# Graph transformer layer and second attention layer over 64 masked graphs

A Trainium2 kernel in raw Bass, and a series of changes to it. Each change is traced through the code, then its result is given.

The 64 graphs are worked in 17 groups, two graphs in the first and last group and four in every other, and a pair of graphs is the unit of attention. Each engine runs its own program, and a turn of the loop serves several groups at once: `gp` gets its norm, projections and scores, `ga` its attention output, `gb` its MLP and second layer, and `gc` its output norm. The tensor engine writes the eight PSUM tensors `bank[0]` to `bank[7]`, which the Scalar and Vector engines empty. From group 2 on, the softmax weights in `p_s` are scaled by `rsum` on GpSimd, transposed in 32 by 32 blocks on the Vector engine and rearranged through the DRAM tensor `parked`. The engines are ordered against one another by semaphores, most of whose awaited counts are worked out from the group, pair and head indices.

## The inputs

The reference program's inputs, by name, type and shape:

~~~text
x: float32 [64, 128, 256]
adj: int32 [64, 128, 128]
L0_gnn_ln1_g: float32 [256]
L0_gnn_ln1_b: float32 [256]
L0_gnn_ln2_g: float32 [256]
L0_gnn_ln2_b: float32 [256]
L0_gnn_wq: float32 [256, 256]
L0_gnn_bq: float32 [256]
L0_gnn_wk: float32 [256, 256]
L0_gnn_bk: float32 [256]
L0_gnn_wv: float32 [256, 256]
L0_gnn_bv: float32 [256]
L0_gnn_wo: float32 [256, 256]
L0_gnn_bo: float32 [256]
L0_gnn_w1: float32 [256, 1024]
L0_gnn_b1: float32 [1024]
L0_gnn_w2: float32 [1024, 256]
L0_gnn_b2: float32 [256]
L1_gnn_Wq: float32 [256, 256]
L1_gnn_Wk: float32 [256, 256]
L1_gnn_Wv: float32 [256, 256]
L1_gnn_Wo: float32 [256, 256]
L1_gnn_bo: float32 [256]
L1_gnn_gamma: float32 [256]
L1_gnn_beta: float32 [256]
~~~

## The kernel

This version passes the check below. Parts that the changes do not touch are left out, as marked.

~~~python
import concourse.bass as bass
from concourse import mybir
from contextlib import ExitStack
GRAPHS, NODES, D = 64, 128, 256
HEADS = 8
HD = D // HEADS
HIDDEN = 4 * D
PER = 4
GROUPS = GRAPHS // PER + 1
TOK = PER * NODES
KT = D // 128
HT = HIDDEN // 128
HPT = 128 // HD
WARM = 10
EPS = 1e-5
SCALE0 = 1.0 / float(HD) ** 0.5
SCALE1 = 1.0 / float(D) ** 0.5
MASKED = -1.0e30
SPLIT = {n: i + 1 for i, n in enumerate(("wk", "wq", "wv", "w1", "w2", "qk1", "vo1"))}
UP_PARTS = ((0, 4), (4, 6), (6, 8))
ALL = slice(None)
def size(g):
    return 2 if isinstance(g, int) and g in (0, GROUPS - 1) else PER
def pairs(g):
    return range(size(g) // 2)
def graph0(g):
    return 0 if isinstance(g, int) and g == 0 else PER * g - 2
def pair0(g):
    return 0 if isinstance(g, int) and g == 0 else 2 * g - 1
def ln0(g):
    return 0 if isinstance(g, int) and g == 0 else 13 * g - 6
def ln_end(g):
    return ln0(g) + 3 * size(g) + 1
def is_last(g):
    return isinstance(g, int) and g == GROUPS - 1
# ... lines 36 to 39 left out
def build(nc, x, adj, ln1_g, ln1_b, ln2_g, ln2_b, wq, bq, wk, bk, wv, bv, wo, bo, w1, b1, w2, b2,
          wq1, wk1, wv1, wo1, bo1, gamma, beta, out):
    f32, f32r, i32 = mybir.dt.float32, mybir.dt.float32r, mybir.dt.int32
    ALU, ACT = mybir.AluOpType, mybir.ActivationFunctionType
# ... lines 44 to 49 left out
    with ExitStack() as ctx:
        def sb(name, shape, dt=f32):
            return ctx.enter_context(nc.sbuf_tensor(name, shape, dt))
        def sem(name):
            return ctx.enter_context(nc.semaphore(name))
# ... lines 55 to 64 left out
        COLS = sum(k for _, _, k in vectors)
# ... lines 66 to 113 left out
        parked = nc.dram_tensor("parked", (2, HPT, NODES // 32, 32, NODES // 32, NODES), f32).ap()
        def by_blocks(g):
            return not (isinstance(g, int) and g < 2)
        def pT_part(g, q, r, place):
            t = pT_of[q]
            return t[:, r, :, 32 * place:32 * place + 32] if by_blocks(g) else t[:, r, place, :]
        def blocks_done(g, q, r):
            return 4 * (pair0(g) - pair0(2) + q) + r + 1
        avT_of = ([a[:, :, :] for a in avT], [h[:, 0, :].rearrange("p (h n) -> p h n", h=4) for h in n2T])
        def home(n, g):
            return (own if is_last(g) else usual)[n]
# ... lines 125 to 140 left out
        bank = [ctx.enter_context(nc.psum_tensor(f"bank{i}", [128, 512], f32)) for i in range(8)]
# ... lines 142 to 186 left out
        act_nxT = sem("act_nxT")
        act_k, act_q, act_v = sem("act_k"), sem("act_q"), sem("act_v")
        act_p, act_pT = sem("act_p"), sem("act_pT")
        act_attn, act_wo, dve_wo = sem("act_attn"), sem("act_wo"), sem("dve_wo")
        act_n2T = sem("act_n2T")
        act_h, act_h_hi = sem("act_h"), sem("act_h_hi")
        act_x2T, act_x2T_hi = sem("act_x2T"), sem("act_x2T_hi")
        act_t, act_vo = sem("act_t"), sem("act_vo")
        act_p1, act_p1T = sem("act_p1"), sem("act_p1T")
        ln_dve = {n: sem(f"ln{n}_dve") for n in (1, 2, 3)}
        dve_nxT = sem("dve_nxT")
        dve_s, dve_r, dve_p = sem("dve_s"), sem("dve_r"), sem("dve_p")
        pool_p = sem("pool_p")
        dve_blocks = sem("dve_blocks")
        park_store, park_load = [sem(f"park_store{q}") for q in range(2)], [sem(f"park_load{q}") for q in range(2)]
        dve_pT, dve_attn, dve_x1 = sem("dve_pT"), sem("dve_attn"), sem("dve_x1")
        dve_n2T = sem("dve_n2T")
        dve_h = sem("dve_h")
        dve_x2 = sem("dve_x2")
        dve_x2T = sem("dve_x2T")
        dve_t, dve_vo = sem("dve_t"), sem("dve_vo")
        dve_s1, dve_r1 = sem("dve_s1"), sem("dve_r1")
        dve_y = sem("dve_y")
        dve_out = sem("dve_out")
        end_dve, end_pool = sem("end_dve"), sem("end_pool")
# ... lines 212 to 220 left out
        END = ((GROUPS - 2, 0), (GROUPS - 2, 1), (GROUPS - 1, 0))
        block = ctx.enter_context(nc.Block())
        @block.sync
        def _(sp):
            def load_x(g):
                if not (isinstance(g, int) and g <= 1):
                    sp.wait_ge(ln_dve[1], ln0(g))
                    sp.wait_ge(pool_xbo, g)
                sp.dma_start(xs[:, 0:size(g), :], group_of(x, "n d", g)).then_inc(x_load, 16)
            def load_adj(g):
                sp.wait_ge(pool_bias, g)
                sp.dma_start(adj_i[:, 0:size(g), :], group_of(adj, "n k", g)).then_inc(adj_load, 16)
            def load_weight(n, dst, src):
                sp.dma_start(dst, src.rearrange("(t p) n -> p t n", p=128)).then_inc(w_load[n], 16)
            def store(g):
                sp.wait_ge(pool_out, 2 * g + 2)
                sp.dma_start(group_of(out, "n d", g), y[:, 0:size(g), :]).then_inc(out_store, 16)
            def store_blocks(g, q):
                sp.wait_ge(dve_blocks, blocks_done(g, q, HPT - 1))
                for a in range(NODES // 32):
                    sp.dma_start(parked[q].rearrange("r b j a x -> j (r b) a x")[:, :, a, :],
                                 pT[32 * a:32 * a + 32, :, :, :].rearrange("p r b x -> p (r b) x")).then_inc(park_store[q], 16)
# ... lines 243 to 247 left out
            def load_row(dst, src, signal):
                sp.dma_start(dst[:, :], src.rearrange("(a d) -> a d", a=1).to_broadcast([128, D])).then_inc(signal, 16)
            sp.dma_start(x_bo[:, 0:2, :], group_of(x, "n d", 0)).then_inc(x0_load, 16)
            load_weight("wk", raw["wk"], wk)
# ... lines 252 to 259 left out
            for t in range(KT):
                sp.dma_start(w1_raw[t], w1[128 * t:128 * t + 128]).then_inc(w_load["w1"], 16)
            for n, src in (("wq1", wq1), ("wk1", wk1), ("wv1", wv1), ("wo1", wo1)):
                sp.dma_start(raw[n], src.rearrange("(t p) n -> p t n", p=128)).then_inc(w_load["l1"], 16)
            load_adj(1)
            for i in range(2):
                load_weight("w2", w2_raw[i], w2[HIDDEN // 2 * i:HIDDEN // 2 * (i + 1)])
            for dst, src in row_loads:
                load_row(dst, src, row_load)
            load_adj(2)
            load_x(2)
            load_adj(3)
            load_x(3)
            store_blocks(2, 0)
            store_blocks(2, 1)
            for q in range(2):
                load_blocks(2, q)
            def turn(gp, gc):
                if not is_last(gp):
                    load_adj(gp + 1)
                store(gc)
                store_blocks(gp, 0)
                if not is_last(gp):
                    load_x(gp + 1)
                    store_blocks(gp, 1)
                for q in pairs(gp):
                    load_blocks(gp, q)
# ... lines 287 to 301 left out
        def _(pe):
# ... lines 303 to 310 left out
            def nodes(b):
                return slice(128 * b, 128 * b + 128)
# ... lines 313 to 444 left out
            def p_transpose(g, q):
                for r in range(HPT):
                    pe.wait_ge(dve_p, 4 * (pair0(g) + q) + r + 1)
                    for place in range(4):
                        last = tr(bank[r][:, nodes(place)], p_s[:, r, place, :], ident[:, :])
                    last.then_inc(pe_pT, 1)
            def attend(g, q):
                if by_blocks(g):
                    pe.wait_ge(park_load[q], 16 * g - 16)
                    if not is_last(g):
                        pe.wait_ge(dve_h, HT * g - HT + 7 + q)
                else:
                    pe.wait_ge(act_pT, 2 * (pair0(g) + q) + 2)
                    pe.wait_ge(dve_pT, 2 * (pair0(g) + q) + 2)
                pe.wait_ge(act_v, pair0(g) + q + 1)
                for place in range(4):
                    b, t = 2 * q + place // 2, place % 2
                    for r in range(HPT):
                        last = mm(bank[at("av", g)[q]][HD * r:HD * r + HD, nodes(place)], v[:, b, HPT * t + r, :],
                                  pT_part(g, q, r, place), start=True, stop=True, tile_position=(0, HD * r))
                last.then_inc(pe_av, 1)
            def out_project(g, q):
                if isinstance(g, int) and g == 0:
                    pe.wait_ge(dve_wo, 1)
                pe.wait_ge(dve_attn, pair0(g) + q + 1)
                for b in range(2):
                    for t in range(KT):
                        last = mm3(bank[at("wo", g)[q]][:, row(b)], both(avT_of[q], ALL, 2 * b + t), both(wo_p, ALL, t),
                                   t == 0, t == KT - 1)
                last.then_inc(pe_wo, 1)
# ... lines 475 to 484 left out
            def mlp_up(g, j, A):
# ... lines 486 to 495 left out
                elif j == 2:
                    pe.wait_ge(dve_y, graph0(g) - 2 if not isinstance(g, int) or g > 1 else graph0(g))
                elif j == 3:
                    pe.wait_ge(dve_y, graph0(g))
                    if isinstance(g, int) and g == 1:
                        pe.wait_ge(act_v, pair0(g + 2))
# ... lines 502 to 547 left out
            def scores1(g):
# ... lines 549 to 554 left out
                last.then_inc(pe_s1, 1)
            def vo_project(g, q, P):
                if isinstance(g, int) and g == 0:
                    pe.wait_ge(dve_lo, SPLIT["vo1"])
                if P and q == 0:
                    pe.wait_ge(act_v, pair0(g + 2) + 1)
                if P and q == 1:
                    pe.wait_ge(dve_x1, pair0(g + 1) + size(g + 1) // 2)
                for b in (2 * q, 2 * q + 1):
                    for t in range(KT):
                        last = mm3(bank[at("vo", g)[q]][:, row(b)], both(home("x2T", g), ALL, t, nodes(b)), both(vo1_p, ALL, t),
                                   t == 0, t == KT - 1)
                last.then_inc(pe_vo, 1)
            def p1_transpose(g):
                if isinstance(g, int) and g == GROUPS - 2:
                    pe.wait_ge(dve_vo, g)
                elif not (is_last(g) or isinstance(g, int) and g == 0):
                    pe.wait_ge(act_vo, g + 1)
                for b in range(size(g)):
                    pe.wait_ge(act_p1, graph0(g) + b + 1)
                    last = tr(bank[at("p1", g)][:, nodes(b)], home("p1", g)[:, b, :], ident[:, :])
                last.then_inc(pe_p1T, 1)
            def attend1(g, q):
                if q == 0:
                    pe.wait_ge(act_p1T, g + 1)
                for b in (2 * q, 2 * q + 1):
                    last = mm(av1_place(g, b), home("p1T", g)[:, b, :], home("vo", g)[:, b, :], start=True, stop=True)
                    if is_last(g):
                        last.then_inc(pe_av1, 1)
                if not is_last(g):
                    last.then_inc(pe_av1, 1)
            def attend1_pairs(g):
# ... lines 587 to 589 left out
                for q in pairs(g):
                    attend1(g, q)
            def turn(gp, ga, gb):
                for j in range(6):
                    mlp_up(gb, j, True)
                norm_transpose(gp)
                mlp_up(gb, 6, True)
                mlp_up(gb, 7, True)
                project_k(gp, 0)
                project_k(gp, 1)
                project_q(gp, 0)
                project_q(gp, 1)
                attend(ga, 0)
                attend(ga, 1)
                scores(gp, 0)
                mlp_down(gb, 0)
                mlp_down(gb, 1, (0,))
                if size(gp) > 2:
                    scores(gp, 1)
                mlp_down(gb, 1, (1,))
                out_project(ga, 0)
                x2_transpose(gb)
                out_project(ga, 1)
                project_v(gp, 0)
                t_project(gb)
                vo_project(gb, 0, True)
                scores1(gb)
                vo_project(gb, 1, True)
                n2_transpose(ga, True)
                p1_transpose(gb)
                if size(gp) > 2:
                    project_v(gp, 1)
                pe.wait_ge(act_vo, gb + 1)
                attend1(gb, 0)
                pe.wait_ge(dve_vo, gb)
                if size(gp) > 2:
                    pe.wait_ge(act_v, pair0(gp) + 2)
                attend1(gb, 1)
# ... lines 628 to 664 left out
            def second_turn():
                for j in range(HT):
                    mlp_up(1, j, True)
                scores(2, 1)
                mlp_down(1, 0)
                mlp_down(1, 1)
                norm_transpose(3)
                project_k(3, 0)
                project_k(3, 1)
                x2_transpose(1)
                project_q(3, 0)
                project_q(3, 1)
                t_project(1)
                attend(2, 0)
                attend(2, 1)
                scores(3, 0)
                out_project(2, 0)
                out_project(2, 1)
                project_v(3, 0)
                scores1(1)
                vo_project(1, 0, True)
                vo_project(1, 1, True)
                scores(3, 1)
                n2_transpose(2, True)
                p1_transpose(1)
                project_v(3, 1)
                pe.wait_ge(act_vo, 2)
                attend1(1, 0)
                pe.wait_ge(dve_vo, 1)
                pe.wait_ge(act_v, pair0(3) + 2)
                attend1(1, 1)
# ... lines 696 to 774 left out
        def _(act):
# ... lines 776 to 778 left out
            def identity(dst, src, **kw):
                return run(dst, src, ACT.Identity, **kw)
            def high(n, w, gain=None):
                act.wait_ge(w_load[n], 16)
                for t in range(KT):
# ... lines 784 to 822 left out
            def exps(g, q, r):
                act.wait_ge(dve_s, 4 * (pair0(g) + q) + r + 1)
                if by_blocks(g):
                    if q == 1:
                        act.wait_ge(dve_blocks, blocks_done(g, 0, r))
                    elif r == 0:
                        act.wait_ge(pe_av, pair0(g))
# ... lines 830 to 870 left out
            def last_x2T(g):
# ... lines 872 to 874 left out
                for t in range(KT):
                    act.wait_ge(dve_x2T, 2 * g + t + 1)
                    identity(home("x2T_f", g)[:, t, toks(g)], bank[at("x2", g)[t]][:, toks(g)]).then_inc(act_x2T, 1)
            def t_copy(g):
                act.wait_ge(pe_t, 2 * g + 1)
                run(home("tT", g)[:, 0, toks(g)], bank[at("t", g)[0]][:, toks(g)], ACT.Identity).then_inc(act_t, 1)
            def exps1(g):
                act.wait_ge(dve_s1, g + 1)
                act.wait_ge(dve_r1, g)
                for b in range(size(g)):
                    p = home("p1", g)[:, b, :]
                    run(p, p, ACT.Exp, scale=-1.0, bias=neg_max1[:, b:b + 1],
                        accum_out=sum1[:, b:b + 1]).then_inc(act_p1, 1)
            def vo_copy(g, q=0):
                act.wait_ge(pe_vo, pair0(g) + q + 1)
                run(home("vo", g)[:, of_pair(q), :], bank[at("vo", g)[q]][:, :].rearrange("p (b d) -> p b d", b=2), ACT.Identity).then_inc(act_vo, 1)
# ... lines 891 to 894 left out
            def turn(gp, ga, gb):
                whole = size(gp) > 2
                run(probe[:, :], minus_half[:, 0:1], ACT.Gelu)
                for j in range(5):
                    gelu(gb, j)
                nxT_copy(gp)
                for j in range(5, HT):
                    gelu(gb, j)
                k_copy(gp, 0)
                k_copy(gp, 1)
                run(probe[:, :], minus_half[:, 0:1], ACT.Exp)
                q_copy(gp, 0)
                q_copy(gp, 1)
                attn_high(ga, 0)
                attn_high(ga, 1)
                for r in range(HPT):
                    exps(gp, 0, r)
                if whole:
                    exps(gp, 1, 0)
                    exps(gp, 1, 1)
                for t in range(KT):
                    x2T_copy(gb, (t,))
                    x2T_high(gb, (t,))
                if whole:
                    exps(gp, 1, 2)
                    exps(gp, 1, 3)
                v_copy(gp, 0)
                t_copy(gb)
                vo_copy(gb)
                exps1(gb)
                n2T_copy(ga)
                p1T_copy(gb)
                if whole:
                    v_copy(gp, 1)
# ... lines 929 to 965 left out
            def second_turn():
                run(probe[:, :], minus_half[:, 0:1], ACT.Gelu)
                for j in range(HT):
                    gelu(1, j)
                run(probe[:, :], minus_half[:, 0:1], ACT.Exp)
                for r in range(HPT):
                    exps(2, 1, r)
                nxT_copy(3)
                k_copy(3, 0)
                k_copy(3, 1)
                for t in range(KT):
                    x2T_copy(1, (t,))
                    x2T_high(1, (t,))
                q_copy(3, 0)
                q_copy(3, 1)
                t_copy(1)
                attn_high(2, 0)
                attn_high(2, 1)
                exps(3, 0, 0)
                exps(3, 0, 1)
                exps(3, 0, 2)
                v_copy(3, 0)
                exps(3, 0, 3)
                vo_copy(1)
                exps1(1)
                exps(3, 1, 0)
                n2T_copy(2)
                p1T_copy(1)
                exps(3, 1, 1)
                v_copy(3, 1)
                exps(3, 1, 2)
                exps(3, 1, 3)
# ... lines 998 to 1068 left out
        def _(dve):
            V = nc.vector
            V.memset(minus_half[:, :], -0.5).then_inc(dve_half, 1)
            def low(dst, src, hi, gain=None):
                if gain is None:
                    return V.tensor_tensor(dst, src, hi.bitcast(f32), ALU.subtract)
                return V.scalar_tensor_tensor(out=dst, in0=src, scalar=gain, in1=hi.bitcast(f32),
                                              op0=ALU.mult, op1=ALU.subtract)
            def shifts_kq():
# ... lines 1078 to 1080 left out
                dve.wait_ge(dve_shift, 3)
                V.tensor_scalar(cols["bq"], cols["bq"], SCALE0, None, ALU.mult).then_inc(dve_shift, 1)
            def shift_v():
                dve.wait_ge(pe_shift, 2)
                V.tensor_tensor(cols["bv"], bank[5][:, 0:KT], cols["bv"], ALU.add).then_inc(dve_shift, 1)
                dve.wait_ge(dve_shift, 5)
                dve.wait_ge(dve_lo, SPLIT["wq"])
                V.tensor_copy(bv_cols, cols["bv"][:, :, None].to_broadcast([128, KT, 128])).then_inc(dve_shift, 1)
            def shift_bo():
                dve.wait_ge(pe_shift, 3)
# ... lines 1091 to 1119 left out
            def sums(n, g, src, graphs):
                for b in graphs:
                    V.bn_stats(ln_of(n, g)["stats"][:, b, :], src[:, b, :]).then_inc(ln_dve[n], 1)
            def moments(n, g):
                t, s, k = ln_of(n, g), ln_dve[n], size(g)
                dve.wait_ge(s, ln0(g) + k)
                dve.sem_inc(stand_dve, 1)
                for b in range(k):
                    V.bn_aggr(t["mv"][:, b, :], t["stats"][:, b, :]).then_inc(s, 1)
                dve.wait_ge(s, ln0(g) + 2 * k)
                dve.wait_ge(ln_pool[n], g)
                V.tensor_scalar(t["ve"][:, 0:k], t["mv"][:, 0:k, 1], EPS, None, ALU.add).then_inc(s, 1)
            def normed(n, g, src, dst):
                t, s = ln_of(n, g), ln_dve[n]
                dve.wait_ge(ln_pool[n], g + 1)
                dve.sem_inc(stand_dve, 1)
                for b in range(size(g)):
                    V.tensor_scalar(dst[:, b, :], src[:, b, :], t["mv"][:, b, 0:1], t["rstd"][:, b:b + 1],
                                    ALU.subtract, ALU.mult).then_inc(s, 1)
            def x_of(g):
                return x_bo if isinstance(g, int) and g == 0 else xs
            def sums1(g):
                if isinstance(g, int) and g == 0:
                    dve.wait_ge(x0_load, 16)
                else:
                    dve.wait_ge(x_load, 16 * g)
                sums(1, g, x_of(g), range(size(g)))
            def norm1(g):
                if not (isinstance(g, int) and g < 2):
                    dve.wait_ge(pe_n2T, 2 * g - 2)
                normed(1, g, x_of(g), nx)
            def nxT_low(g):
                for t in range(KT):
                    dve.wait_ge(act_nxT, 2 * g + t + 1)
                    low(nxT[1][:, t, toks(g)], bank[at("nx", g)[t]][:, toks(g)], nxT[0][:, t, toks(g)]).then_inc(dve_nxT, 1)
            def biased(g, q, r):
                dve.wait_ge(pe_s, pair0(g) + q + 1)
                if q == 0 and r == 0:
                    dve.wait_ge(pool_bias, g + 1)
                    if not by_blocks(g):
                        dve.wait_ge(pe_av, pair0(g))
                dve.sem_inc(stand_dve, 1)
                for place in range(4):
                    scored = bank[r][:, NODES * place:NODES * place + NODES]
                    last = V.tensor_tensor_reduce(
                        scored if by_blocks(g) else p_s[:, r, place, :], scored,
                        bias0[:, 2 * q + place // 2, :], -1.0, -3.0 * MASKED, ALU.add, ALU.min, neg_max[:, r, place:place + 1])
                last.then_inc(dve_s, 1)
            def inverse(g, q, r):
                dve.wait_ge(act_p, 4 * (pair0(g) + q) + r + 1)
                V.reciprocal(rsum[:, r, :], psum[:, r, :]).then_inc(dve_r, 1)
            def divided(g, q, r):
                count = 4 * (pair0(g) + q) + r + 1
                inverse(g, q, r)
                dve.wait_ge(dve_r, count)
                V.tensor_tensor(p_s[:, r, :, :], bank[r][:, :].rearrange("p (h n) -> p h n", h=4),
                                rsum[:, r, :, None].to_broadcast([128, 4, NODES]), ALU.mult).then_inc(dve_p, 1)
            def blocks(g, q, r):
                dve.wait_ge(pool_p, blocks_done(g, q, r))
                if r == 0:
                    if q == 0:
                        dve.wait_ge(pe_av, pair0(g) - 1)
                    else:
                        dve.wait_ge(park_store[0], 64 * g - 64)
                V.transpose(pT[:, r, :, :].rearrange("p b (l i) -> p l b i", l=4),
                            p_s[:, r, :, :].rearrange("p l (b j) -> p l b j", j=32)).then_inc(dve_blocks, 1)
            def pT_copy(g, q, r):
                dve.wait_ge(pe_pT, 4 * (pair0(g) + q) + r + 1)
                V.tensor_copy(pT_of[q][:, r, :, :], bank[r][:, :].rearrange("p (h n) -> p h n", h=4)).then_inc(dve_pT, 1)
            def low_wo():
                dve.wait_ge(act_wo, 1)
                low(wo_p[1][:, :, :], raw["wo"], wo_p[0][:, :, :]).then_inc(dve_wo, 1)
            def attn_low(g, q):
                dve.wait_ge(act_attn, pair0(g) + q + 1)
                low(avT_of[q][1], bank[at("av", g)[q]][:, :].rearrange("p (h n) -> p h n", h=4),
                    avT_of[q][0]).then_inc(dve_attn, 1)
            def residual1(g, q, B):
                dve.wait_ge(pe_wo, pair0(g) + q + 1)
                if q == 0:
                    dve.wait_ge(pool_xbo, g + 1)
                    if B:
                        dve.wait_ge(pool_x1b, g)
                V.tensor_tensor(x1[:, of_pair(q), :], bank[at("wo", g)[q]][:, :].rearrange("p (b d) -> p b d", b=2),
                                x_bo[:, of_pair(q), :], ALU.add).then_inc(dve_x1, 1)
            def sums2(g, q):
                dve.wait_ge(dve_x1, pair0(g) + q + 1)
                dve.sem_inc(stand_dve, 1)
                sums(2, g, x1, (2 * q, 2 * q + 1))
            def norm2(g):
                normed(2, g, x1, nx)
            def n2T_low(g):
                for t in range(KT):
                    dve.wait_ge(act_n2T, 2 * g + t + 1)
                    low(n2T[1][:, t, toks(g)], bank[at("n2", g)[t]][:, toks(g)], n2T[0][:, t, toks(g)]).then_inc(dve_n2T, 1)
            def h_low(g, i):
                j = hidden(g, i)
                dve.wait_ge(act_h_hi, HT * g + i + 1)
                low(hT[1][:, j, toks(g)], up_place(g, j), hT[0][:, j, toks(g)]).then_inc(dve_h, 1)
            def last_residual2(g, b):
# ... lines 1219 to 1221 left out
                V.tensor_tensor(home("x2", g)[:, b, :], bank[at("down", g)[b]][:, 0:D], x1_b2[:, b, :], ALU.add).then_inc(dve_x2, 1)
            def residual2(g, q):
                dve.wait_ge(pe_down, pair0(g) + q + 1)
                if q == 0:
                    dve.wait_ge(pool_x1b, g + 1)
                    dve.wait_ge(dve_y, graph0(g))
                V.tensor_tensor(home("x2", g)[:, of_pair(q), :], bank[at("down", g)[q]][:, :].rearrange("p (b d) -> p b d", b=2),
                                x1_b2[:, of_pair(q), :], ALU.add).then_inc(dve_x2, 1)
            def x2T_low(g):
                for t in range(KT):
                    dve.wait_ge(act_x2T_hi, 2 * g + t + 1)
                    x_p = home("x2T", g)
                    low(x_p[1][:, t, toks(g)], bank[at("x2", g)[t]][:, toks(g)], x_p[0][:, t, toks(g)]).then_inc(dve_x2T, 1)
            def t_copy(g):
                dve.wait_ge(pe_t, 2 * g + 2)
                V.tensor_copy(home("tT", g)[:, 1, toks(g)], bank[at("t", g)[1]][:, toks(g)]).then_inc(dve_t, 1)
            def biased1(g):
                dve.wait_ge(pe_s1, g + 1)
                dve.wait_ge(pool_pen1, g + 1)
                dve.sem_inc(stand_dve, 1)
                for b in range(size(g)):
                    last = V.tensor_tensor_reduce(home("p1", g)[:, b, :], bank[at("s1", g)][:, NODES * b:NODES * b + NODES],
                                                  pen1[:, b, :], -1.0, -3.0 * MASKED, ALU.add, ALU.min, neg_max1[:, b:b + 1])
                last.then_inc(dve_s1, 1)
            def vo_copy(g, q=1):
                dve.wait_ge(pe_vo, pair0(g) + q + 1)
                V.tensor_copy(vo[:, of_pair(q), :], bank[at("vo", g)[q]][:, :].rearrange("p (b d) -> p b d", b=2)).then_inc(dve_vo, 1)
            def inverse_sums1(g):
                dve.wait_ge(act_p1, graph0(g) + size(g))
                V.reciprocal(rsum1[:, 0:size(g)], sum1[:, 0:size(g)]).then_inc(dve_r1, 1)
            def residual3(g, q):
                if q == 0:
                    dve.wait_ge(dve_r1, g + 1)
                    dve.wait_ge(pool_x2b, g + 1)
                    if not is_last(g):
                        dve.wait_ge(out_store, 16 * g)
                if not is_last(g):
                    dve.wait_ge(pe_av1, pair0(g) + q + 1)
                for b in (2 * q, 2 * q + 1):
                    if is_last(g):
                        dve.wait_ge(pe_av1, pair0(g) + b + 1)
                    V.scalar_tensor_tensor(out=home("y", g)[:, b, :], in0=av1_place(g, b),
                                           scalar=rsum1[:, b:b + 1], in1=home("x2", g)[:, b, :],
                                           op0=ALU.mult, op1=ALU.add).then_inc(dve_y, 1)
            def sums3(g):
                dve.wait_ge(dve_y, graph0(g) + size(g))
                dve.sem_inc(stand_dve, 1)
                sums(3, g, home("y", g), range(size(g)))
            def norm3(g):
                normed(3, g, home("y", g), home("y", g))
            def end_sums(u):
                g, q = END[u]
                dve.wait_ge(dve_y, graph0(g) + 2 * q + 2)
                dve.sem_inc(stand_dve, 1)
                for b in (2 * q, 2 * q + 1):
                    V.bn_stats(ln_of(3, g)["stats"][:, b, :], home("y", g)[:, b, :]).then_inc(end_dve, 1)
            def end_moments(u):
# ... lines 1279 to 1285 left out
                dve.wait_ge(end_dve, 7 * u + 4)
                V.tensor_scalar(t["ve"][:, of_pair(q)], t["mv"][:, of_pair(q), 1], EPS, None, ALU.add).then_inc(end_dve, 1)
            def end_gained(u):
                g, q = END[u]
                o, t = home("y", g), ln_of(3, g)
                dve.wait_ge(row_load, ROWS_ALL)
                for b in (2 * q, 2 * q + 1):
                    V.scalar_tensor_tensor(out=o[:, b, :], in0=o[:, b, :], scalar=t["mv"][:, b, 0:1], in1=rows["gamma"][:, :],
                                           op0=ALU.subtract, op1=ALU.mult).then_inc(end_dve, 1)
            def end_shifted(u):
                g, q = END[u]
# ... lines 1297 to 1299 left out
                for b in (2 * q, 2 * q + 1):
                    V.scalar_tensor_tensor(out=o[:, b, :], in0=o[:, b, :], scalar=t["rstd"][:, b:b + 1], in1=rows["beta"][:, :],
                                           op0=ALU.mult, op1=ALU.add).then_inc(dve_out, 1)
            def turn(gp, ga, gb, gc):
                whole = size(gp) > 2
                sums1(gp)
# ... lines 1306 to 1365 left out
            def first_turn():
# ... lines 1367 to 1391 left out
                l1_low(1, "vo1", vo1_p, 1.0)
                divided(1, 1, 2)
                x2T_low(0)
                divided(1, 1, 3)
                pT_copy(1, 1, 1)
                pT_copy(1, 1, 3)
                attn_low(1, 1)
                residual1(1, 1, True)
                t_copy(0)
                sums2(1, 1)
                moments(2, 1)
                biased(2, 0, 0)
                biased1(0)
                norm2(1)
                inverse_sums1(0)
                for r in range(1, HPT):
                    biased(2, 0, r)
                n2T_low(1)
                residual3(0, 0)
                for r in range(HPT):
                    inverse(2, 0, r)
            def second_turn():
                sums1(3)
                moments(1, 3)
                blocks(2, 0, 0)
                blocks(2, 0, 1)
                h_low(1, 0)
                norm1(3)
                h_low(1, 1)
                blocks(2, 0, 2)
                blocks(2, 0, 3)
                h_low(1, 2)
                sums3(0)
                h_low(1, 3)
                moments(3, 0)
                h_low(1, 4)
                h_low(1, 5)
                norm3(0)
                h_low(1, 6)
                h_low(1, 7)
                for r in range(HPT):
                    biased(2, 1, r)
                residual2(1, 0)
                for r in range(HPT):
                    inverse(2, 1, r)
                    if r:
                        blocks(2, 1, r - 1)
                blocks(2, 1, 3)
                residual2(1, 1)
                nxT_low(3)
                x2T_low(1)
                t_copy(1)
                attn_low(2, 0)
                attn_low(2, 1)
                for r in range(HPT):
                    biased(3, 0, r)
                inverse(3, 0, 0)
                residual1(2, 0, True)
                inverse(3, 0, 1)
                blocks(3, 0, 0)
                residual1(2, 1, True)
                sums2(2, 0)
                sums2(2, 1)
                inverse(3, 0, 2)
                moments(2, 2)
                inverse(3, 0, 3)
                blocks(3, 0, 1)
                norm2(2)
                biased1(1)
                vo_copy(1)
                blocks(3, 0, 2)
                blocks(3, 0, 3)
                for r in range(HPT):
                    biased(3, 1, r)
                n2T_low(2)
                inverse_sums1(1)
                for r in range(HPT):
                    inverse(3, 1, r)
                residual3(1, 0)
                residual3(1, 1)
                for r in range(HPT):
                    blocks(3, 1, r)
            def last_turn(ga, gb, gc):
                sums3(gc)
                h_low(gb, 0)
                moments(3, gc)
                h_low(gb, 1)
                h_low(gb, 2)
                attn_low(ga, 0)
                h_low(gb, 3)
                norm3(gc)
                residual1(ga, 0, True)
                h_low(gb, 4)
                sums2(ga, 0)
# ... lines 1486 to 1527 left out
            dve.wait_ge(dve_cols, 1)
            V.tensor_scalar(ln1_gs[:, :], cols["ln1_g"], SCALE0, None, ALU.mult).then_inc(dve_shift, 1)
            norm1(0)
            low_weight("wk", wk_p, cols["ln1_g"])
# ... lines 1532 to 1557 left out
            shifts_up(2)
            low_w1(1)
            norm2(0)
            biased(1, 0, 0)
            n2T_low(0)
            for r in range(1, HPT):
                biased(1, 0, r)
            divided(1, 0, 0)
            low_w2(0)
            divided(1, 0, 1)
            low_w2(1)
            first_turn()
            second_turn()
            with dve.Fori(3, GROUPS - 2) as g:
                turn(g + 1, g, g - 1, g - 2)
            turn(GROUPS - 1, GROUPS - 2, GROUPS - 3, GROUPS - 4)
            last_turn(GROUPS - 1, GROUPS - 2, GROUPS - 3)
        @block.gpsimd
        def _(pool):
            P = nc.gpsimd
            P.memset(ident[:, :], 0.0).then_inc(pool_ident, 1)
            pool.wait_ge(pool_ident, 1)
            P.affine_select(out=ident[:, :], in_=ident[:, :], compare_op=ALU.not_equal, fill=1.0, base=0,
                            pattern=[[-1, 128]], channel_multiplier=1).then_inc(pool_ident, 1)
            def row_of(n, k):
                return rows[n][:, None, :].to_broadcast([128, k, D])
            def rstd(n, g):
                k = size(g)
                pool.wait_ge(ln_dve[n], ln0(g) + 2 * k + 1)
                t = ln_of(n, g)
                P.tensor_tensor(t["rstd"][:, 0:k], t["ve"][:, 0:k], minus_half[:, 0:k], ALU.pow).then_inc(ln_pool[n], 1)
# ... lines 1589 to 1593 left out
            def adjacency(g):
# ... lines 1595 to 1600 left out
                pool.sem_inc(stand_pool, 1)
                P.tensor_scalar(pen0[:, 0:k, :], adj_g[:, 0:k, :], 0.0, MASKED, ALU.is_le, ALU.mult).then_inc(pool_pen0, 1)
            def edges(g):
                k = size(g)
                pool.wait_ge(pool_adj, g + 1)
                pool.wait_ge(pool_bias, g)
                pool.sem_inc(stand_pool, 1)
                P.tensor_scalar(adj_s[:, 0:k, :], adj_g[:, 0:k, :], 0.1, None, ALU.mult).then_inc(pool_edge, 1)
                pool.wait_ge(pool_edge, 2 * g + 1)
                P.tensor_tensor(adj_s[:, 0:k, :], adj_s[:, 0:k, :], adj_g[:, 0:k, :], ALU.mult).then_inc(pool_edge, 1)
            def bias(g):
                k = size(g)
# ... lines 1613 to 1616 left out
            def mask1(g):
                k = size(g)
                pool.wait_ge(dve_s1, g)
                pool.wait_ge(pool_adj_f, g + 1)
                pool.sem_inc(stand_pool, 1)
                P.tensor_scalar(pen1[:, 0:k, :], adj_f[:, 0:k, :], 0.0, MASKED, ALU.is_equal, ALU.mult).then_inc(pool_pen1, 1)
            def move_up(g):
                k = size(g)
                pool.wait_ge(pool_adj, g + 1)
                pool.wait_ge(pool_pen1, g)
                pool.sem_inc(stand_pool, 1)
                P.tensor_copy(adj_f[:, 0:k, :], adj_g[:, 0:k, :]).then_inc(pool_adj_f, 1)
# ... lines 1629 to 1632 left out
            def x_plus_bo(g):
                k = size(g)
                pool.wait_ge(x_load, 16 * g)
                pool.wait_ge(dve_x1, pair0(g))
                P.tensor_tensor(x_bo[:, 0:k, :], xs[:, 0:k, :], row_of("bo", k), ALU.add).then_inc(pool_xbo, 1)
            def x1_plus_b2(g):
                k = size(g)
                pool.wait_ge(dve_x1, pair0(g) + k // 2)
                if isinstance(g, int) and g == 0:
                    pool.wait_ge(row_load, ROWS_ALL)
                    pool.wait_ge(pe_l1_mm, 1)
                else:
                    pool.wait_ge(dve_x2, pair0(g))
                P.tensor_tensor(x1_b2[:, 0:k, :], x1[:, 0:k, :], row_of("b2", k), ALU.add).then_inc(pool_x1b, 1)
            def x2_plus_bo(g):
                k = size(g)
                pool.wait_ge(pe_x2T, 2 * g + 2)
                x = home("x2", g)
                P.tensor_tensor(x[:, 0:k, :], x[:, 0:k, :], row_of("bo1", k), ALU.add).then_inc(pool_x2b, 1)
            def gain(g, graphs):
                pool.wait_ge(ln_dve[3], ln_end(g) - size(g) + graphs)
                o = home("y", g)
                P.tensor_tensor(o[:, 0:graphs, :], o[:, 0:graphs, :], row_of("gamma", graphs), ALU.mult).then_inc(pool_out, 1)
            def offset(g, graphs):
                pool.wait_ge(pool_out, 2 * g + 1)
                o = home("y", g)
                P.tensor_tensor(o[:, 0:graphs, :], o[:, 0:graphs, :], row_of("beta", graphs), ALU.add).then_inc(pool_out, 1)
            def normal(g, q, r):
                pool.wait_ge(dve_r, 4 * (pair0(g) + q) + r + 1)
                P.tensor_tensor(p_s[:, r, :, :], p_s[:, r, :, :], rsum[:, r, :, None].to_broadcast([128, 4, NODES]),
                                ALU.mult).then_inc(pool_p, 1)
            def first_turn():
                rstd(1, 2)
                pool.wait_ge(ln_dve[1], ln_end(2))
                adjacency(2)
                edges(2)
                bias(2)
                x2_plus_bo(0)
                rstd(2, 1)
                pool.wait_ge(ln_dve[2], ln_end(1))
                x_plus_bo(2)
                x1_plus_b2(1)
                mask1(1)
                move_up(2)
                for r in range(HPT):
                    normal(2, 0, r)
            def second_turn():
                rstd(1, 3)
                pool.wait_ge(ln_dve[1], ln_end(3))
                adjacency(3)
                edges(3)
                rstd(3, 0)
                gain(0, 2)
                offset(0, 2)
                bias(3)
                for r in range(HPT):
                    normal(2, 1, r)
                x2_plus_bo(1)
                for r in range(HPT):
                    normal(3, 0, r)
                rstd(2, 2)
                pool.wait_ge(ln_dve[2], ln_end(2))
                x_plus_bo(3)
                x1_plus_b2(2)
                mask1(2)
                move_up(3)
                for r in range(HPT):
                    normal(3, 1, r)
            def turn(gp, ga, gb, gc):
                rstd(1, gp)
                pool.wait_ge(ln_dve[1], ln_end(gp))
                adjacency(gp)
                edges(gp)
                bias(gp)
                rstd(3, gc)
                gain(gc, size(gc))
                offset(gc, size(gc))
                for r in range(HPT):
                    normal(gp, 0, r)
                x2_plus_bo(gb)
                if size(gp) > 2:
                    for r in range(3):
                        normal(gp, 1, r)
                rstd(2, ga)
                pool.wait_ge(ln_dve[2], ln_end(ga))
                if size(gp) > 2:
                    normal(gp, 1, 3)
                x_plus_bo(gp)
                x1_plus_b2(ga)
                mask1(ga)
                move_up(gp)
            def last_turn(ga, gb, gc):
                rstd(3, gc)
                pool.wait_ge(ln_dve[3], ln_end(gc))
                gain(gc, size(gc))
                offset(gc, size(gc))
                rstd(2, ga)
                pool.wait_ge(ln_dve[2], ln_end(ga))
                x1_plus_b2(ga)
# ... lines 1732 to 1759 left out
_INS = ['x', 'adj', 'L0_gnn_ln1_g', 'L0_gnn_ln1_b', 'L0_gnn_ln2_g', 'L0_gnn_ln2_b', 'L0_gnn_wq', 'L0_gnn_bq',
# ... lines 1761 to 1763 left out
def kernel(**inputs):
# ... lines 1765 to 1770 left out
    for name in _INS:
        a = _np.ascontiguousarray(inputs[name])
        arrays[f"in_{name}"] = a
        args.append(nc.dram_tensor(f"in_{name}", a.shape, _mybir.dt.from_np(a.dtype), kind="ExternalInput").ap())
    args.append(nc.dram_tensor("out_0", (GRAPHS, NODES, D), _mybir.dt.float32, kind="ExternalOutput").ap())
# ... lines 1776 to 1779 left out
~~~

## The check

Each version is built for the chip and then run in the instruction-level simulator with its race detector on. The run must end, and the outputs must be finite and agree with the reference within bounds. A version can fail by a data race (a PSUM bank conflict among them), a semaphore race, a deadlock, NaN or inf, wrong values, a read of memory that it has not written, or a refusal by the build. The simulator fills memory that was never written with NaN and refuses most reads of bytes that still belong to an earlier tile.

## Change 1, to the kernel above

~~~diff
--- before.py
+++ after.py
@@ -196,7 +196,6 @@
         ln_dve = {n: sem(f"ln{n}_dve") for n in (1, 2, 3)}
         dve_nxT = sem("dve_nxT")
         dve_s, dve_r, dve_p = sem("dve_s"), sem("dve_r"), sem("dve_p")
-        pool_p = sem("pool_p")
         dve_blocks = sem("dve_blocks")
         park_store, park_load = [sem(f"park_store{q}") for q in range(2)], [sem(f"park_load{q}") for q in range(2)]
         dve_pT, dve_attn, dve_x1 = sem("dve_pT"), sem("dve_attn"), sem("dve_x1")
@@ -1175,7 +1174,10 @@
                 V.tensor_tensor(p_s[:, r, :, :], bank[r][:, :].rearrange("p (h n) -> p h n", h=4),
                                 rsum[:, r, :, None].to_broadcast([128, 4, NODES]), ALU.mult).then_inc(dve_p, 1)
             def blocks(g, q, r):
-                dve.wait_ge(pool_p, blocks_done(g, q, r))
+                dve.wait_ge(dve_r, 4 * (pair0(g) + q) + r + 1)
+                V.tensor_tensor(p_s[:, r, :, :], p_s[:, r, :, :], rsum[:, r, :, None].to_broadcast([128, 4, NODES]),
+                                ALU.mult).then_inc(dve_p, 1)
+                dve.wait_ge(dve_p, 4 * (pair0(g) + q) + r + 1)
                 if r == 0:
                     if q == 0:
                         dve.wait_ge(pe_av, pair0(g) - 1)
@@ -1657,10 +1659,6 @@
                 pool.wait_ge(pool_out, 2 * g + 1)
                 o = home("y", g)
                 P.tensor_tensor(o[:, 0:graphs, :], o[:, 0:graphs, :], row_of("beta", graphs), ALU.add).then_inc(pool_out, 1)
-            def normal(g, q, r):
-                pool.wait_ge(dve_r, 4 * (pair0(g) + q) + r + 1)
-                P.tensor_tensor(p_s[:, r, :, :], p_s[:, r, :, :], rsum[:, r, :, None].to_broadcast([128, 4, NODES]),
-                                ALU.mult).then_inc(pool_p, 1)
             def first_turn():
                 rstd(1, 2)
                 pool.wait_ge(ln_dve[1], ln_end(2))
@@ -1674,8 +1672,6 @@
                 x1_plus_b2(1)
                 mask1(1)
                 move_up(2)
-                for r in range(HPT):
-                    normal(2, 0, r)
             def second_turn():
                 rstd(1, 3)
                 pool.wait_ge(ln_dve[1], ln_end(3))
@@ -1685,19 +1681,13 @@
                 gain(0, 2)
                 offset(0, 2)
                 bias(3)
-                for r in range(HPT):
-                    normal(2, 1, r)
                 x2_plus_bo(1)
-                for r in range(HPT):
-                    normal(3, 0, r)
                 rstd(2, 2)
                 pool.wait_ge(ln_dve[2], ln_end(2))
                 x_plus_bo(3)
                 x1_plus_b2(2)
                 mask1(2)
                 move_up(3)
-                for r in range(HPT):
-                    normal(3, 1, r)
             def turn(gp, ga, gb, gc):
                 rstd(1, gp)
                 pool.wait_ge(ln_dve[1], ln_end(gp))
@@ -1707,16 +1697,9 @@
                 rstd(3, gc)
                 gain(gc, size(gc))
                 offset(gc, size(gc))
-                for r in range(HPT):
-                    normal(gp, 0, r)
                 x2_plus_bo(gb)
-                if size(gp) > 2:
-                    for r in range(3):
-                        normal(gp, 1, r)
                 rstd(2, ga)
                 pool.wait_ge(ln_dve[2], ln_end(ga))
-                if size(gp) > 2:
-                    normal(gp, 1, 3)
                 x_plus_bo(gp)
                 x1_plus_b2(ga)
                 mask1(ga)
~~~

The change moves the multiplication of `p_s` by `rsum` from `normal` on GpSimd into `blocks` on the Vector engine, counts it on `dve_p`, and removes `pool_p`. Two things are to be checked: whether the `dve_p` count awaited in `blocks`, continuing from `divided`, covers the multiply just issued, and whether each `rsum[:, r, :]` still holds its own pair's values when `blocks` reads it.

`p_transpose` numbers the `dve_p` increments of `divided` as `4 * (pair0(g) + q) + r + 1`, and groups 0 and 1, which hold pairs 0 to 2, end at 12. `pair0(2)` is 3, so `blocks(2, 0, 0)` issues increment 13 and awaits 13. `second_turn` calls `blocks` in pair and head order, so 14 to 24 follow through `blocks(3, 0, 3)`. Each wait equals all increments issued so far, so `V.transpose` starts only after its own multiply has completed.

`rsum[:, r, :]` is written by `inverse`, which first awaits `act_p` for the same index. `blocks` then awaits `dve_r` at that index, 13 for `(2, 0, 0)`. The next writer is the following pair's `inverse`: `second_turn` issues all `blocks(2, 0, r)` before `inverse(2, 1, 0)`, all `blocks(2, 1, r)` before `inverse(3, 0, 0)`, and `blocks(3, 0, 3)` before `inverse(3, 1, 0)`. The `dve_p` wait also finishes each multiply before a later reciprocal on that queue. The loop's Vector `turn` is not printed, but the waits give the same order there: the next pair's `inverse` needs `act_p` from `exps`, which awaits `dve_blocks` at `blocks_done(g, 0, r)` for a second pair and `pe_av` at `pair0(g)` for the next group's first pair. Every `normal` call goes together with the only wait on `pool_p`.

Verdict: it passes the check.

Result: the version passed the check.

## Change 2, to the kernel above

~~~diff
--- before.py
+++ after.py
@@ -566,12 +566,12 @@
                                    t == 0, t == KT - 1)
                 last.then_inc(pe_vo, 1)
             def p1_transpose(g):
+                pe.wait_ge(act_p1, graph0(g) + size(g))
                 if isinstance(g, int) and g == GROUPS - 2:
                     pe.wait_ge(dve_vo, g)
                 elif not (is_last(g) or isinstance(g, int) and g == 0):
                     pe.wait_ge(act_vo, g + 1)
                 for b in range(size(g)):
-                    pe.wait_ge(act_p1, graph0(g) + b + 1)
                     last = tr(bank[at("p1", g)][:, nodes(b)], home("p1", g)[:, b, :], ident[:, :])
                 last.then_inc(pe_p1T, 1)
             def attend1(g, q):
~~~

The change replaces the wait on `act_p1` before each transpose in `p1_transpose` by one wait, at the top of the function, for the group's full count. Two things are to be checked: whether every transpose still follows the `act_vo` or `dve_vo` wait that frees `bank[at("p1", g)]`, and whether `act_p1` reaches `graph0(g) + size(g)` without needing anything the tensor queue issues after that wait.

Inside `p1_transpose(1)` the queue now meets `act_p1` at 2 + 4 = 6, then `act_vo` at 2, then four `tr` calls. For `GROUPS - 2` the middle wait is `dve_vo`. The branch that frees `bank[at("p1", g)]` still stands ahead of the loop, so every write to that bank follows it. The count 6 is group 0's two increments plus all four of group 1, so each `home("p1", g)[:, b, :]` is complete when it is read.

`exps1(1)` awaits `dve_s1` at 2 and `dve_r1` at 1, and its loop of four exponentials contains no wait. `dve_s1` comes from `biased1(1)`, which needs `pe_s1` from `scores1(1)`. `vo_copy(1)`, ahead of it on the Scalar queue, needs `pe_vo` at 2 from `vo_project(1, 0, True)`. Both calls precede `p1_transpose(1)` on the tensor queue. Of the transposes only the last raises `pe_p1T`, and in the kernel that one already stood behind count 6. The earlier transposes signal nobody, so holding them back withholds no increment that another engine awaits.

Verdict: it passes the check.

Result: the version passed the check.

## Change 3, on top of change 1

~~~diff
--- before.py
+++ after.py
@@ -1403,76 +1403,26 @@
                 sums2(1, 1)
                 moments(2, 1)
                 biased(2, 0, 0)
+                biased(2, 0, 1)
+                norm2(1)
                 biased1(0)
-                norm2(1)
+                biased(2, 0, 2)
+                biased(2, 0, 3)
+                n2T_low(1)
                 inverse_sums1(0)
-                for r in range(1, HPT):
-                    biased(2, 0, r)
-                n2T_low(1)
+                for r in range(HPT):
+                    inverse(2, 0, r)
+                blocks(2, 0, 0)
+                blocks(2, 0, 1)
+                for r in range(HPT):
+                    biased(2, 1, r)
+                blocks(2, 0, 2)
+                blocks(2, 0, 3)
                 residual3(0, 0)
                 for r in range(HPT):
-                    inverse(2, 0, r)
-            def second_turn():
-                sums1(3)
-                moments(1, 3)
-                blocks(2, 0, 0)
-                blocks(2, 0, 1)
-                h_low(1, 0)
-                norm1(3)
-                h_low(1, 1)
-                blocks(2, 0, 2)
-                blocks(2, 0, 3)
-                h_low(1, 2)
-                sums3(0)
-                h_low(1, 3)
-                moments(3, 0)
-                h_low(1, 4)
-                h_low(1, 5)
-                norm3(0)
-                h_low(1, 6)
-                h_low(1, 7)
+                    inverse(2, 1, r)
                 for r in range(HPT):
-                    biased(2, 1, r)
-                residual2(1, 0)
-                for r in range(HPT):
-                    inverse(2, 1, r)
-                    if r:
-                        blocks(2, 1, r - 1)
-                blocks(2, 1, 3)
-                residual2(1, 1)
-                nxT_low(3)
-                x2T_low(1)
-                t_copy(1)
-                attn_low(2, 0)
-                attn_low(2, 1)
-                for r in range(HPT):
-                    biased(3, 0, r)
-                inverse(3, 0, 0)
-                residual1(2, 0, True)
-                inverse(3, 0, 1)
-                blocks(3, 0, 0)
-                residual1(2, 1, True)
-                sums2(2, 0)
-                sums2(2, 1)
-                inverse(3, 0, 2)
-                moments(2, 2)
-                inverse(3, 0, 3)
-                blocks(3, 0, 1)
-                norm2(2)
-                biased1(1)
-                vo_copy(1)
-                blocks(3, 0, 2)
-                blocks(3, 0, 3)
-                for r in range(HPT):
-                    biased(3, 1, r)
-                n2T_low(2)
-                inverse_sums1(1)
-                for r in range(HPT):
-                    inverse(3, 1, r)
-                residual3(1, 0)
-                residual3(1, 1)
-                for r in range(HPT):
-                    blocks(3, 1, r)
+                    blocks(2, 1, r)
             def last_turn(ga, gb, gc):
                 sums3(gc)
                 h_low(gb, 0)
@@ -1569,7 +1519,7 @@
             divided(1, 0, 1)
             low_w2(1)
             first_turn()
-            second_turn()
+            turn(3, 2, 1, 0)
             with dve.Fori(3, GROUPS - 2) as g:
                 turn(g + 1, g, g - 1, g - 2)
             turn(GROUPS - 1, GROUPS - 2, GROUPS - 3, GROUPS - 4)
~~~

The change reorders the Vector engine's `first_turn`, moves group 2's second-pair scores and all its `blocks` calls into it, and replaces `second_turn` there by `turn(3, 2, 1, 0)`. Two things are to be checked: whether the Vector order of `turn(3, 2, 1, 0)` fits the other engines' `second_turn`, and whether `pe_s` can satisfy `biased(2, 1, 0)` before `residual3(0, 0)` has raised `dve_y`.

`turn(3, 2, 1, 0)` begins with `sums1(gp)`, which needs `x_load` at 48, and `load_x(3)` stands ahead of `store_blocks(2, 0)` on the sync queue. The call is issued only after all of `first_turn` on the same in-order queue, so its order matters only if `first_turn` ends.

`first_turn` now issues `biased(2, 1, r)` ahead of `residual3(0, 0)`. `biased(2, 1, 0)` awaits `pe_s` at `pair0(2)` + 1 + 1 = 5, and the fifth increment belongs to `scores(2, 1)`. On the tensor queue that call stands in `second_turn`, after the loop of `mlp_up(1, j, True)` over eight values of `j`. At `j == 2`, with `g` equal to 1, `mlp_up` awaits `dve_y` at `graph0(1)` = 2. Those two increments come from `residual3(0, 0)`, one for each graph of group 0.

So the Vector engine stops with `pe_s` at 4 and `residual3(0, 0)` still behind it. `dve_y` stays at 0, `mlp_up(1, 2, True)` cannot start its matmuls, and `scores(2, 1)` is never reached. Each queue waits for the other, and `turn(3, 2, 1, 0)` never begins.

Verdict: it deadlocks.

Result: the version deadlocked.

~~~text
DeadlockException: Deadlock detected!
simulate(): machine quiescent with 19 timeline(s) still parked — deadlock:
  Core 0: DVE waits for PE, PE waits for DVE.
  The program has branches, so an instruction said to be still to come may never run.
  Core 0: DVE is stuck at I-3916 (EventSemaphore, just before kernel.py:1163): pe_s (Sem132) is 4 and must be >= 5. PE I-1002 (Matmult, kernel.py:441) would add 1, but comes 52 instructions after I-944, where PE is stuck; 5 more instructions would add to it.
  Core 0: PE is stuck at I-944 (Matmult, kernel.py:305): dve_y (Sem186) is 0 and must be >= 2. D
~~~
